# A change to a kernel

A Trainium2 kernel in raw Bass. Each change is traced through the code before it is run; then its result is given, and at the end why.

## The inputs

The reference program's inputs, by name, type and shape:

~~~text
L0_attn_x: float32 [16, 512, 128]
L0_attn_w_q: float32 [128, 128]
L0_attn_w_k: float32 [128, 32]
L0_attn_w_v: float32 [128, 32]
L0_attn_w_o: float32 [128, 128]
L0_ffn_Wr: float32 [8, 128]
L0_ffn_br: float32 [8]
L0_ffn_W1: float32 [8, 512, 128]
L0_ffn_b1: float32 [8, 512]
L0_ffn_W2: float32 [8, 128, 512]
L0_ffn_b2: float32 [8, 128]
L0_ffn_gamma: float32 [128]
L0_ffn_beta: float32 [128]
~~~

## The kernel

This version passes the check below. Parts that the changes do not touch are left out, as marked.

~~~python
import numpy as np
import concourse.bass as bass
from concourse import mybir
from contextlib import ExitStack
BATCH, SEQ, D = 16, 512, 128
HEADS, KV, HD = 16, 4, 8
REP = HEADS // KV
E, F = 8, 512
P = 128
T = SEQ // P
FC = F // P
QK = (HEADS + KV) * HD
QKV = QK + KV * HD
CAP, EPS, THETA = 50.0, 1e-5, 10000.0
TERMS = 8
ROWS = TERMS * HD
SLOT = 1024
MASKS = 7
SLOTS = 5
TILES = BATCH * T
PICKS = 2
NT = TILES * PICKS + E - 1
LAG, H_LAG = 4, 2
FIRST_MOE, LAST_MOE = 4, 12
PER_BATCH = 18
NSLOT = (LAST_MOE - FIRST_MOE) * PER_BATCH
assert NSLOT >= NT + LAG
X_RING, O_RING = 9, 4
LEAD = X_RING // 2
W_RING, W_LEAD = 4, 1
T_RING = 3
E_TILES = LAG + NSLOT + W_LEAD
ZERO_ROWS = 10
SCATTERS = TILES * PICKS // (FIRST_MOE * KV)
NEWTON = 11
# ... lines 36 to 46 left out
PLACE = diag_slots()
def build_program(nc, x, w_q, w_k, w_v, w_o, b1t, w1t, w2t, wrt, br, b2, gamma, beta, rope, out):
    f32 = mybir.dt.float32
    bf16 = mybir.dt.bfloat16
    i32 = mybir.dt.int32
    ALU = mybir.AluOpType
    ACT = mybir.ActivationFunctionType
    X = mybir.AxisListType.X
    ctx = ExitStack()
    with ctx:
        def sb(name, shape, dt=f32):
            return ctx.enter_context(nc.sbuf_tensor(name, shape, dt))
        def sem(name):
            return ctx.enter_context(nc.semaphore(name))
        rows_in = nc.dram_tensor("rows_in", [-(-(NSLOT + LEAD) // ZERO_ROWS) * ZERO_ROWS * P, D], f32).ap()
        rows_out = nc.dram_tensor("rows_out", [NSLOT * P, D], f32).ap()
# ... lines 63 to 73 left out
        cos2 = sb("cos2", [P, T, HD])
        sin2 = sb("sin2", [P, T, HD])
        ident = sb("ident", [P, P])
        ident_b = sb("ident_b", [P, P], bf16)
        before = sb("before", [P, P], bf16)
# ... lines 79 to 87 left out
        qk = sb("qk", [P, T, HEADS + KV, HD])
        qk_a = sb("qk_a", [P, T, HEADS + KV, HD])
        qk_b = sb("qk_b", [P, T, HEADS + KV, HD])
        ms = sb("ms", [P, T * (HEADS + KV)])
        rms = sb("rms", [P, T * (HEADS + KV)])
        rms_tmp = sb("rms_tmp", [P, T * (HEADS + KV)])
        parts = [sb(f"part{i}", [P, T, HEADS + KV, HD], bf16) for i in range(3)]
# ... lines 95 to 110 left out
        space = sb("space", [P, 3968])
        def cuts(of=space):
            at = [0]
            def cut(n, dt=f32):
                v = of[:, at[0]:at[0] + n]
                at[0] += n
                assert at[0] <= of.shape[1], at[0]
                return v if dt == f32 else v.bitcast(dt)
            return cut
# ... lines 120 to 152 left out
        ps_score = [ctx.enter_context(nc.psum_tensor(f"ps_score{i}", [P, SLOT], f32)) for i in range(2)]
        ps_y = ctx.enter_context(nc.psum_tensor("ps_y", [P, SEQ], f32))
        ps_misc = [ctx.enter_context(nc.psum_tensor(f"ps_misc{i}", [P, 512], f32)) for i in range(3)]
# ... lines 156 to 161 left out
        pro_lg_full, pro_lg_done = sem("pro_lg_full"), sem("pro_lg_done")
        route, gap_ready, gap_exp, slots_ready = sem("route"), sem("gap_ready"), sem("gap_exp"), sem("slots_ready")
        onehot_ready = sem("onehot_ready")
        scattered = [sem(f"scattered{i}") for i in range(2)]
        tile_e_ready = sem("tile_e_ready")
        ew_loaded = sem("ew_loaded")
        xn_ready = sem("xn_ready")
        misc_full, misc_free = sem("misc_full"), sem("misc_free")
        qk_ready, sq_ready = sem("qk_ready"), sem("sq_ready")
        ms_ready, rms_chain = sem("ms_ready"), sem("rms_chain")
        qkn_ready, rope_ready, rope_step = sem("qkn_ready"), sem("rope_ready"), sem("rope_step")
        rows_ready, split_ready = sem("rows_ready"), sem("split_ready")
        kT_half = sem("kT_half")
        score_full, score_free = sem("score_full"), sem("score_free")
        exp_done, mask_done = sem("exp_done"), sem("mask_done")
        pv_done, y_free = sem("pv_done"), sem("y_free")
        den_ready = sem("den_ready")
        xs_loaded = [sem(f"xs_loaded{i}") for i in range(X_RING)]
        w1_loaded = [sem(f"w1_loaded{i}") for i in range(W_RING)]
        o_ready = sem("o_ready")
        o_stored = [sem(f"o_stored{i}") for i in range(O_RING)]
        space_clear = sem("space_clear")
        gathered = [sem(f"gathered{i}") for i in range(2)]
        c_chain, combined = sem("c_chain"), sem("combined")
        out_stored = [sem(f"out_stored{i}") for i in range(2)]
        dve_tick, pool_tick = sem("dve_tick"), sem("pool_tick")
        def order(first, last, moe, comb):
            def s(g, k):
                return ("scores", g, k)
            steps = (
                (s(0, 0), s(0, 1), "slot", ("y_transpose_prev", 2), "normalise_x", "x_transpose", "slot", s(0, 2), s(0, 3),
                 ("pv_prev", 3), "slot", s(0, 4), ("qkv", 0), ("qkv", 1), "slot"),
                (s(1, 0), s(1, 1), "slot", ("qk_rms", 0), ("y_transpose_prev", 3), "slot", s(1, 2), s(1, 3), ("qk_rms", 1),
                 "slot", ("pv", 0), "slot", s(1, 4), ("qk_rms", 2), "slot"),
                (s(2, 0), s(2, 1), "slot", "y_tok_transpose_prev", ("split", 0), "slot", ("y_transpose", 0), s(2, 2), s(2, 3),
                 ("pv", 1), "slot", ("split", 1), s(2, 4), "slot", "out_proj_prev", ("k_transpose", 0), ("k_transpose", 1),
                 ("q_transpose", 0), "slot"),
                (s(3, 0), s(3, 1), "slot", ("y_transpose", 1), ("q_transpose", 1), "slot", ("q_transpose", 2), s(3, 2), s(3, 3),
                 ("pv", 2), "slot", ("q_transpose", 3), s(3, 4), "slot"))
            out = []
            for g in range(KV):
                for part in steps[g]:
                    if part != "slot" or moe:
                        out.append(part if isinstance(part, tuple) else (part,))
                if comb:
                    out.append(("combine", g))
            if first:
                out = [o for o in out if not o[0].endswith("_prev")]
            if last:
                out = [o for o in out if o[0] not in ("normalise_x", "x_transpose", "qkv", "qk_rms", "split", "k_transpose", "q_transpose")]
            return out
        MISC = ("y_transpose_prev", "y_transpose", "y_tok_transpose_prev", "out_proj_prev", "x_transpose", "qkv",
                "k_transpose", "q_transpose")
        PRE = 9 + 4
        FIRST_USES, MID_USES = (sum(o[0] in MISC for o in order(k, False, False, False)) for k in (True, False))
        SLOT_USES = 2
        LAST_USES = sum(o[0] in MISC for o in order(False, True, False, False))
        MOE_USES = MID_USES + SLOT_USES * PER_BATCH
        assert MID_USES % 3 == 0 and sum(o[0] == "slot" for o in order(False, False, True, False)) == PER_BATCH
        def misc_base(b):
            if not isinstance(b, int):
                return b * MOE_USES - (MOE_USES * FIRST_MOE - misc_base(FIRST_MOE))
            if b == 0:
                return PRE
            return PRE + FIRST_USES + MID_USES * (b - 1) + SLOT_USES * PER_BATCH * (min(max(b, FIRST_MOE), LAST_MOE) - FIRST_MOE)
        EARLY = [(0, k) for k in range(SLOTS)] + [(1, 0), (1, 1)]
        class Misc:
            def __init__(self, eng, b):
                self.eng, self.k = eng, 0
                self.base = 0 if b is None else misc_base(b)
                self.phase = self.base % 3 if isinstance(self.base, int) else misc_base(FIRST_MOE) % 3
            def fill(self):
                n = self.base + self.k
                if not isinstance(n, int) or n >= 3:
                    self.eng.wait_ge(misc_free, n - 2)
                bank = ps_misc[(self.phase + self.k) % 3]
                self.k += 1
                return bank
            def drain(self):
                bank = ps_misc[(self.phase + self.k) % 3]
                self.k += 1
                self.eng.wait_ge(misc_full, self.base + self.k)
                return bank
        block = ctx.enter_context(nc.Block())
        def batches(body):
            for b in range(FIRST_MOE):
                body(b, b % 2)
            yield
            for b in range(LAST_MOE, BATCH):
                body(b, b % 2)
            yield
        def kind(b):
            number = isinstance(b, int)
            return number and b == 0, number and b == BATCH - 1, not number, number and b >= LAST_MOE
        def moe_batches(eng, body):
            with eng.Fori(FIRST_MOE // 2, LAST_MOE // 2) as i:
                body(i * 2, 0)
                body(i * 2 + 1, 1)
        def slot_number(b, s):
            return b * PER_BATCH - (FIRST_MOE * PER_BATCH - s) if FIRST_MOE * PER_BATCH >= s else b * PER_BATCH + (s - FIRST_MOE * PER_BATCH)
        def rounds(b, par, ring):
            per_batch = 16 * PER_BATCH // ring
            return (b - par) * per_batch - FIRST_MOE * per_batch
        @block.sync
        def _(sp):
            def load(b, par):
                sp.dma_start(x_res[:, bass.ds(b * (T * D), T * D)].rearrange("p (t d) -> p t d", t=T),
                             x[bass.ds(b, 1), :, :].rearrange("o (t p) d -> p (o t) d", p=P)).then_inc(x_loaded[par], 16)
            for b in range(2):
                load(b, b)
            with sp.Fori(1, BATCH // 2) as i:
                for par in range(2):
                    sp.wait_ge(x_loaded[par], i * 16)
                    load(i * 2 + par, par)
            sp.wait_ge(zero_made, 1)
            span = P * ZERO_ROWS
            for n in range(rows_in.shape[0] // span):
                sp.dma_start(rows_in[n * span:(n + 1) * span, :].rearrange("(p r) d -> p (r d)", r=ZERO_ROWS),
                             zero_rows).then_inc(zeroed, 16)
            sp.wait_ge(scattered[0], 16 * TILES)
            sp.dma_start(w2_sb.rearrange("p (k d) -> p k d", d=D), w2t).then_inc(ew_loaded, 16)
            sp.wait_ge(space_clear, 1)
            for k in range(O_RING):
                sp.dma_start(rows_out[k * P:(k + 1) * P, :], o_row[k]).then_inc(o_stored[k], 16)
            for k in range(O_RING):
                sp.wait_ge(o_stored[k], 16)
            def load_rows(n, k):
                sp.dma_start(xs[k % X_RING], rows_in[bass.ds(n * P, P), :]).then_inc(xs_loaded[k % X_RING], 16)
            def load_w1(n, k):
                e = sp.value_load(tile_e[0:1, bass.ds(n + LAG, 1)], min_val=0, max_val=E - 1)
                sp.dma_start(w1_t[k % W_RING], w1t[:, bass.ds(e * F, F)]).then_inc(w1_loaded[k % W_RING], 16)
            sp.wait_ge(scattered[0], 16 * TILES)
            sp.wait_ge(scattered[1], 16 * TILES)
            for n in range(LEAD):
                load_rows(n, n)
            for n in range(-H_LAG, W_LEAD):
                load_w1(n, n)
            with sp.Fori(0, NSLOT // (2 * PER_BATCH)) as i:
                for k in range(2 * PER_BATCH):
                    n = i * (2 * PER_BATCH) + k
                    load_rows(n + LEAD, k + LEAD)
                    sp.wait_ge(o_ready, n + 1)
                    load_w1(n + W_LEAD, k + W_LEAD)
                    sp.dma_start(rows_out[bass.ds(n * P, P), :], o_row[k % O_RING]).then_inc(o_stored[k % O_RING], 16)
            for c in range(BATCH):
                sp.wait_ge(combined, c + 1)
                sp.dma_start(out[c].rearrange("(t p) d -> p t d", p=P),
                             fin[c % 2].rearrange("p (t d) -> p t d", t=T)).then_inc(out_stored[c % 2], 16)
            for par in range(2):
                sp.wait_ge(out_stored[par], 16 * (BATCH // 2))
        @block.gpsimd
        def _(pool):
# ... lines 314 to 321 left out
            nc.gpsimd.iota(slot_nr[:, :], pattern=[[1, E_TILES]], base=-LAG, channel_multiplier=0,
                           allow_small_or_imprecise_dtypes=True).then_inc(consts_made, 1)
            pool.wait_ge(consts_made, 9)
            for i in range(2):
                nc.gpsimd.memset(v_aug[i][:, :, :, HD:HD + 1], 1.0).then_inc(consts_made, 1)
            nc.gpsimd.affine_select(out=ident[:, :], in_=ident[:, :], compare_op=ALU.not_equal, fill=1.0, base=0,
                                    pattern=[[-1, P]], channel_multiplier=1).then_inc(consts_made, 1)
            nc.gpsimd.affine_select(out=before[:, :], in_=before[:, :], compare_op=ALU.is_gt, fill=0.0, base=0,
                                    pattern=[[1, P]], channel_multiplier=-1).then_inc(consts_made, 1)
            pool.wait_ge(consts_made, 13)
            nc.gpsimd.tensor_copy(ident_b[:, :], ident[:, :]).then_inc(consts_made, 1)
            for dst, src in ((w_qkv[:, 0:HEADS * HD], w_q), (w_qkv[:, HEADS * HD:QK], w_k), (w_qkv[:, QK:QKV], w_v),
# ... lines 334 to 339 left out
                             (gb[:, 1, :], beta.rearrange("(o e) -> o e", o=1).broadcast_to([P, D]))):
                pool.dma_start(dst, src).then_inc(w_loaded, 16)
            with pool.Fori(0, BATCH // 2) as i:
                for par in range(2):
                    b = i * 2 + par
                    pool.wait_ge(pro_xn, b * 4 + 4)
                    pool.sem_inc(pool_tick, 1)
                    nc.gpsimd.tensor_copy(xn_all[:, bass.ds(b * (T * D), T * D)],
                                          pro_xn_buf[par].rearrange("p t d -> p (t d)")).then_inc(pro_copied, 1)
            pool.wait_ge(w_loaded, 16 * 12)
            def mask(b, g, unit):
                pool.wait_ge(exp_done, (b * 4 + g) * 2 + (unit + 1))
                pool.sem_inc(pool_tick, 1)
                for s in (0, 1) if unit == 0 else (2, 3, 4):
# ... lines 354 to 360 left out
                    for part in blocks:
                        nc.gpsimd.affine_select(out=part, in_=part, compare_op=ALU.is_ge, fill=0.0, base=0,
                                                pattern=[[0, part.shape[1]], [1, P]], channel_multiplier=-1)\
                            .then_inc(mask_done, 1)
            def scatter(n):
                t, j = n // PICKS, n % PICKS
                pool.indirect_dma_start(rows_in, bass.IndirectOffsetOnAxis(ap=slot_i[:, j, t:t + 1], axis=0),
                                        xn_all[:, t * D:(t + 1) * D], None).then_inc(scattered[t // (TILES // 2)], 16)
            def gather(c, t):
                for j in range(PICKS):
                    pool.indirect_dma_start(picked[c % 2][:, t, j, :], None, rows_out,
                                            bass.IndirectOffsetOnAxis(ap=oslot_i[:, j, c * T + t:c * T + t + 1], axis=0))\
                        .then_inc(gathered[c % 2], 16)
            def body(b, par):
                first, last, moe, comb = kind(b)
                for g in range(KV):
                    if comb:
                        c = (b - LAST_MOE) * KV + g
                        if c == 0:
                            for k in range(O_RING):
                                pool.wait_ge(o_stored[k], 16 * (NSLOT // O_RING + 1))
                        if c >= 2:
                            pool.wait_ge(combined, c - 1)
                    for unit in range(2):
                        mask(b, g, unit)
                        if first and g == 0:
                            if unit == 0:
                                continue
                            pool.wait_ge(slots_ready, 1)
                            pool.wait_ge(zeroed, 16 * (rows_in.shape[0] // (P * ZERO_ROWS)))
                            pool.wait_ge(pro_copied, BATCH)
                            for n in range(SCATTERS):
                                scatter(n)
                        elif not moe and not comb:
                            for n in range(SCATTERS // 2):
                                scatter((b * KV + g) * SCATTERS + unit * (SCATTERS // 2) + n)
                        if comb:
                            for t in range(T // 2):
# ... lines 399 to 404 left out
        def _(act):
            def take_xT(b, par, first):
                act.wait_ge(pro_xT_full, b + 1)
                if not first:
                    act.wait_ge(pro_lg_full, b - 1)
                nc.scalar.activation(pro_xnT_buf[par], ps_score[par][:, 0:512], ACT.Copy).then_inc(pro_xT_done, 1)
            for b in range(2):
                take_xT(b, b, True)
            with act.Fori(1, BATCH // 2) as i:
                for par in range(2):
                    take_xT(i * 2 + par, par, False)
            def tanh(b, g, k):
                n = b * 4 + g
                act.wait_ge(score_full, n * SLOTS + (k + 1))
                if k == 0 and not (kind(b)[0] and g < 2):
                    act.wait_ge(pv_done, n - 1)
                nc.scalar.activation(probs[g % 2][:, k * SLOT:(k + 1) * SLOT], ps_score[(SLOTS * g + k) % 2][:, :],
                                     ACT.Tanh, scale=1.0 / (CAP * HD ** 0.5)).then_inc(score_free, 1)
            def exp(b, g, k0, k1):
                act.wait_ge(score_free, (b * 4 + g) * SLOTS + k1)
                v = probs[g % 2][:, k0 * SLOT:k1 * SLOT]
                nc.scalar.activation(v, v, ACT.Exp, scale=CAP).then_inc(exp_done, 1)
            def body(b, par):
                for g in range(KV):
                    if kind(b)[0] and g == 1:
                        act.wait_ge(zeroed, 16 * (rows_in.shape[0] // (P * ZERO_ROWS)))
                        act.wait_ge(gap_ready, 1)
                        nc.scalar.activation(gap_e, gap, ACT.Exp).then_inc(gap_exp, 1)
                        act.wait_ge(tile_e_ready, 1)
                    tanh(b, g, 0)
                    tanh(b, g, 1)
                    exp(b, g, 0, 2)
                    tanh(b, g, 2)
                    tanh(b, g, 3)
                    tanh(b, g, 4)
                    exp(b, g, 2, SLOTS)
            run = batches(body)
            next(run)
            moe_batches(act, body)
            next(run)
        @block.tensor
        def _(pe):
            pe.wait_ge(consts_made, 14)
            pe.wait_ge(w_loaded, 16 * 12)
            def pro_transpose(b, par, first):
                pe.wait_ge(pro_xn, b * 4 + 4)
                if not first:
                    pe.wait_ge(pro_xT_done, b - 1)
                for t in range(T):
                    last = nc.tensor.transpose(ps_score[par][:, t * P:(t + 1) * P], pro_xn_buf[par][:, t, :], ident[:, :])
                last.then_inc(pro_xT_full, 1)
            def logits(b, par, first):
                if not first:
                    pe.wait_ge(pro_lg_done, b - 1)
                pe.wait_ge(pro_xT_done, b + 1)
                for t in range(T):
                    last = nc.tensor.matmul(ps_score[par][:, 512 + t * E:512 + (t + 1) * E], pro_xnT_buf[par][:, t * P:(t + 1) * P],
                                            wr_sb[:, :], start=(t == 0), stop=True, skip_group_check=True)
                last.then_inc(pro_lg_full, 1)
# ... lines 464 to 476 left out
            def scores(b, g, par, k):
# ... lines 478 to 489 left out
                last.then_inc(score_full, 1)
            def pv(b, g, par):
                n = b * 4 + g
                pe.wait_ge(mask_done, n * MASKS + MASKS)
# ... lines 494 to 502 left out
            def four_transposes(bank, part):
                for t in range(T):
                    last = nc.tensor.transpose(bank[:, t * P:(t + 1) * P], part(t), ident[:, :])
                last.then_inc(misc_full, 1)
            def y_transpose(misc, b, g):
                pe.wait_ge(y_free, b * 4 + (g + 1))
                four_transposes(misc.fill(), lambda t: y_raw[g % 2][:, t * P:(t + 1) * P])
            def y_tok_transpose(misc, used):
                pe.wait_ge(misc_free, used)
                four_transposes(misc.fill(), lambda t: y_tok[:, t, :])
            def out_proj(misc, used):
                pe.wait_ge(misc_free, used)
                bank = misc.fill()
                for t in range(T):
                    last = nc.tensor.matmul(bank[:, t * P:(t + 1) * P], yT[:, t * P:(t + 1) * P], w_out[:, :],
                                            start=(t == 0), stop=True, skip_group_check=True)
                last.then_inc(misc_full, 1)
            def x_transpose(misc, b):
                pe.wait_ge(xn_ready, b * 4 + 4)
                four_transposes(misc.fill(), lambda t: xn[:, t, :])
            def qkv(misc, half, used):
                pe.wait_ge(misc_free, used)
                bank = misc.fill()
                for v in range(2):
                    t = 2 * half + v
                    last = nc.tensor.matmul(bank[:, v * QKV:(v + 1) * QKV], xnT[:, t * P:(t + 1) * P], w_qkv[:, :],
                                            start=(v == 0), stop=True, skip_group_check=True)
                last.then_inc(misc_full, 1)
            def k_transpose(misc, b, which):
                pe.wait_ge(rows_ready, b * 9 + 9)
                bank = misc.fill()[:, :].bitcast(bf16)
# ... lines 534 to 539 left out
                last.then_inc(misc_full, 1)
            def q_transpose(misc, t):
                bank = misc.fill()[:, :].bitcast(bf16)
                for j in range(HEADS // 2):
                    last = nc.tensor.transpose(bank[:, j * P:(j + 1) * P],
                                               q_rows[:, t, 2 * j:2 * j + 2, :, :].rearrange("p h r d -> p (h r d)"),
                                               ident_b[:, :])
                last.then_inc(misc_full, 1)
            def expert_of(n, ahead):
                return pe.value_load(tile_e[0:1, bass.ds(n + ahead, 1)], min_val=0, max_val=E - 1)
            def slot(misc, b, par, s, before_it):
                n, k = slot_number(b, s), par * PER_BATCH + s
                e_out = expert_of(n, 0)
                bank = misc.fill()
                pe.wait_ge(xs_loaded[k % X_RING], rounds(b, par, X_RING) + 16 * (k // X_RING + 1))
                nc.tensor.transpose(bank[:, 0:P], xs[k % X_RING], ident[:, :])
                pe.wait_ge(misc_free, before_it)
                for c in range(FC):
                    last = nc.tensor.matmul(bank[:, P:2 * P], hT[(k - LAG) % T_RING][:, c * P:(c + 1) * P],
                                            w2_sb[:, bass.ds(e_out * F + c * P, P)], start=False, stop=(c == FC - 1),
                                            skip_group_check=True)
                last.then_inc(misc_full, 1)
                bank = misc.fill()
                m = k - H_LAG
                pe.wait_ge(w1_loaded[m % W_RING], rounds(b, par, W_RING) + 16 * (m // W_RING + 1 + (m % W_RING >= W_RING - H_LAG)))
                for c in range(FC):
                    last = nc.tensor.matmul(bank[:, c * P:(c + 1) * P], w1_t[m % W_RING][:, c * P:(c + 1) * P],
                                            xsT[m % T_RING], start=(c == 0), stop=True, skip_group_check=True)
                last.then_inc(misc_full, 1)
# ... lines 569 to 574 left out
            for t in range(T):
                q_transpose(misc, t)
            pe.wait_ge(misc_free, 9)
            for g, k in EARLY:
                scores(0, g, 0, k)
# ... lines 580 to 584 left out
            last.then_inc(misc_full, 1)
            pe.wait_ge(misc_free, 10)
            bank = misc.fill()
            for e in range(E):
# ... lines 589 to 592 left out
            for half in range(2):
                bank = misc.fill()
                nc.tensor.matmul(bank[:, :].rearrange("p (e c) -> p e c", e=half_e), before[:, :],
                                 oh_b[:, half * half_e:(half + 1) * half_e, :], start=True, stop=False, skip_group_check=True)
                for v in range(half_e):
                    last = nc.tensor.matmul(bank[:, v * P:(v + 1) * P], tot_b[:, half * half_e + v, :], before[:, :],
                                            start=False, stop=True, skip_group_check=True)
                last.then_inc(misc_full, 1)
            def body(b, par):
                misc = Misc(pe, b)
                first, last, moe, comb = kind(b)
                if not first:
                    pe.wait_ge(misc_free, misc.base)
                s, ends = 0, [0, 0]
                for part, *a in order(first, last, moe, comb):
                    if part == "scores":
                        if not (first and (a[0], a[1]) in EARLY):
                            scores(b, a[0], par, a[1])
                    elif part == "pv":
                        pv(b, a[0], par)
                    elif part == "pv_prev":
                        pv(b - 1, a[0], 1 - par)
                    elif part in ("y_transpose", "y_transpose_prev"):
                        y_transpose(misc, b - (part != "y_transpose"), a[0])
                        if part == "y_transpose_prev":
                            y_used = misc.base + misc.k
                    elif part == "y_tok_transpose_prev":
                        y_tok_transpose(misc, y_used)
                        yT_used = misc.base + misc.k
                    elif part == "out_proj_prev":
                        out_proj(misc, yT_used)
                    elif part == "x_transpose":
                        x_transpose(misc, b + 1)
                        x_used = misc.base + misc.k
# ... lines 627 to 642 left out
            b = BATCH - 1
            misc = Misc(pe, b)
            misc.k = LAST_USES
            pv(b, KV - 1, 1)
            y_transpose(misc, b, 2)
            y_transpose(misc, b, 3)
            y_tok_transpose(misc, misc.base + misc.k)
            out_proj(misc, misc.base + misc.k)
        @block.vector
        def _(dve):
            V = nc.vector
            V.memset(zero_rows, 0.0).then_inc(zero_made, 1)
            def newton(sem_, base, a, y, tmp):
                def link(ins, k):
                    ins.then_inc(sem_, 1)
                    if k < NEWTON:
                        dve.wait_ge(sem_, base + k)
                link(V.tensor_scalar(tmp.bitcast(i32), a.bitcast(i32), 1, None, ALU.logical_shift_right), 1)
                link(V.tensor_scalar(y.bitcast(i32), tmp.bitcast(i32), -1.0, float(0x5f3759df), ALU.mult, ALU.add), 2)
                for n in range(3):
                    link(V.tensor_tensor(tmp, y, y, ALU.mult), 3 * n + 3)
                    link(V.scalar_tensor_tensor(tmp, tmp, -0.5, a, ALU.mult, ALU.mult), 3 * n + 4)
                    link(V.scalar_tensor_tensor(y, tmp, 1.5, y, ALU.add, ALU.mult), 3 * n + 5)
            def row_stats(b, par, count):
                dve.wait_ge(x_loaded[par], count)
                for t in range(T):
                    V.bn_stats(stats[par][:, t, :], x_res[:, bass.ds(b * (T * D) + t * D, D)]).then_inc(stat_done, 1)
            def mean_var(b, par):
                dve.wait_ge(stat_done, b * T + T)
                dve.sem_inc(dve_tick, 1)
                for t in range(T):
                    V.bn_aggr(mv_tmp[par][:, t, :], stats[par][:, t, :]).then_inc(aggr_done, 1)
                dve.wait_ge(aggr_done, b * T + T)
                V.tensor_copy(mv[:, bass.ds(b * T, T), :], mv_tmp[par][:, :, :]).then_inc(mv_ready, 1)
            row_stats(0, 0, 16)
# ... lines 678 to 684 left out
            dve.wait_ge(mv_ready, BATCH)
            V.tensor_scalar(ve, mv[:, :, 1], EPS, None, ALU.add).then_inc(ln_chain, 1)
            dve.wait_ge(ln_chain, 1)
            newton(ln_chain, 1, ve, rstd[:, :], nr_tmp)
            dve.wait_ge(ln_chain, 1 + NEWTON)
            def normalise(b, dst, done):
                for t in range(T):
                    V.tensor_scalar(dst[:, t, :], x_res[:, bass.ds(b * (T * D) + t * D, D)],
                                    mv[:, bass.ds(b * T + t, 1), 0], rstd[:, bass.ds(b * T + t, 1)],
                                    ALU.subtract, ALU.mult).then_inc(done, 1)
            def take_logits(b, par):
                dve.wait_ge(pro_lg_full, b + 1)
                V.tensor_tensor(lg[:, bass.ds(b * T, T), :],
                                ps_score[par][:, 512:512 + T * E].rearrange("p (t e) -> p t e", e=E),
                                br_sb[:, :].unsqueeze(1).broadcast_to([P, T, E]), ALU.add).then_inc(pro_lg_done, 1)
            dve.wait_ge(w_loaded, 16 * 12)
            dve.wait_ge(consts_made, 14)
# ... lines 702 to 712 left out
            def take(misc, dst):
                bank = misc.drain()
                V.tensor_copy(dst, bank[:, :]).then_inc(misc_free, 1)
            def take_qkv(misc, par, half):
                bank = misc.drain()[:, 0:2 * QKV].rearrange("p (u c) -> p u c", u=2)
                V.tensor_copy(qk[:, 2 * half:2 * half + 2, :, :].rearrange("p u h d -> p u (h d)"),
                              bank[:, :, 0:QK]).then_inc(qk_ready, 1)
                V.tensor_copy(v_aug[par][:, 2 * half:2 * half + 2, :, 0:HD],
                              bank[:, :, QK:QKV].rearrange("p u (g d) -> p u g d", g=KV)).then_inc(misc_free, 1)
            def qk_square(b):
                dve.wait_ge(qk_ready, 2 * b + 2)
                V.tensor_tensor(qk_a[:, :, :, :], qk[:, :, :, :], qk[:, :, :, :], ALU.mult).then_inc(sq_ready, 1)
                dve.wait_ge(sq_ready, b + 1)
                V.tensor_reduce(ms[:, :], qk_a[:, :, :, :].rearrange("p t h d -> p (t h) d"), X, ALU.add).then_inc(ms_ready, 1)
                dve.wait_ge(ms_ready, 2 * b + 1)
                V.tensor_scalar(ms[:, :], ms[:, :], 1.0 / HD, EPS, ALU.mult, ALU.add).then_inc(ms_ready, 1)
            def qk_root(b):
                dve.wait_ge(ms_ready, 2 * b + 2)
                newton(rms_chain, b * NEWTON, ms[:, :], rms[:, :], rms_tmp[:, :])
            def qk_rotate(b):
                dve.wait_ge(rms_chain, b * NEWTON + NEWTON)
                v = qk[:, :, :, :].rearrange("p t h d -> p (t h) d")
                V.tensor_tensor(v, v, rms[:, :].unsqueeze(2).broadcast_to([P, T * (HEADS + KV), HD]), ALU.mult).then_inc(qkn_ready, 1)
                dve.wait_ge(qkn_ready, b + 1)
                V.tensor_tensor(qk_a[:, :, :, :], qk[:, :, :, :],
                                cos2[:, :, :].unsqueeze(2).broadcast_to([P, T, HEADS + KV, HD]), ALU.mult).then_inc(rope_step, 1)
                for half in range(2):
                    o, s = HD // 2 * half, HD // 2 * (1 - half)
                    V.tensor_tensor(
                        qk_b[:, :, :, o:o + HD // 2],
                        qk[:, :, :, s:s + HD // 2],
                        sin2[:, :, o:o + HD // 2].unsqueeze(2).broadcast_to([P, T, HEADS + KV, HD // 2]), ALU.mult).then_inc(rope_step, 1)
                dve.wait_ge(rope_step, 3 * b + 3)
                V.tensor_tensor(qk_a[:, :, :, :], qk_a[:, :, :, :], qk_b[:, :, :, :], ALU.add).then_inc(rope_ready, 1)
            def split(b):
                dve.wait_ge(rope_ready, b + 1)
                V.tensor_copy(parts[0][:, :, :, :], qk_a[:, :, :, :]).then_inc(split_ready, 1)
                dve.wait_ge(split_ready, 4 * b + 1)
                V.tensor_tensor(qk_b[:, :, :, :], qk_a[:, :, :, :], parts[0][:, :, :, :], ALU.subtract).then_inc(split_ready, 1)
                dve.wait_ge(split_ready, 4 * b + 2)
                V.tensor_copy(parts[1][:, :, :, :], qk_b[:, :, :, :]).then_inc(split_ready, 1)
                dve.wait_ge(split_ready, 4 * b + 3)
                V.tensor_tensor(parts[2][:, :, :, :], qk_b[:, :, :, :], parts[1][:, :, :, :], ALU.subtract).then_inc(split_ready, 1)
            def lay_rows(b):
                dve.wait_ge(split_ready, 4 * b + 4)
                for n, part in enumerate(parts):
                    c = len(range(n, TERMS, 3))
                    for var in range(2):
                        V.tensor_copy(k_rows[:, :, :, var, n:TERMS:3, :],
                                      part[:, :, HEADS:HEADS + KV, :].unsqueeze(3).broadcast_to([P, T, KV, c, HD])).then_inc(rows_ready, 1)
                    c = min(3, TERMS - 3 * n)
                    V.tensor_copy(q_rows[:, :, :, 3 * n:3 * n + c, :],
                                  part[:, :, 0:HEADS, :].unsqueeze(3).broadcast_to([P, T, HEADS, c, HD])).then_inc(rows_ready, 1)
            qk_rms = (qk_square, qk_root, qk_rotate)
            def take_k(misc, par, which):
                bank = misc.drain()[:, :].bitcast(bf16).rearrange("p (u c) -> p u c", u=2)
                V.tensor_copy(kT[par][0:ROWS, 2 * which:2 * which + 2, 0, :], bank[0:ROWS]).then_inc(kT_half, 1)
                V.tensor_copy(kT[par][ROWS:P, 2 * which:2 * which + 2, 1, :], bank[ROWS:P]).then_inc(misc_free, 1)
            def take_q(misc, par, t):
                bank = misc.drain()[:, :].bitcast(bf16).rearrange("p (j c) -> p j c", c=P)
                V.tensor_copy(qT[par][:, :, t * P:(t + 1) * P], bank).then_inc(misc_free, 1)
            def take_y(b, g):
                dve.wait_ge(pv_done, b * 4 + (g + 1))
                V.tensor_copy(y_raw[g % 2][:, :], ps_y[:, :]).then_inc(y_free, 1)
            def normalise_y(misc, b, g):
                bank = misc.drain()[:, :].rearrange("p (th c) -> p th c", c=32)
                V.reciprocal(den[g % 2][:, :], bank[:, :, HD]).then_inc(den_ready, 1)
                dve.wait_ge(den_ready, b * 4 + (g + 1))
                V.tensor_tensor(
                    y_tok[:, :, g * REP * HD:(g + 1) * REP * HD].rearrange("p t (h d) -> p t h d", d=HD),
                    bank[:, :, 0:HD].rearrange("p (t h) d -> p t h d", t=T),
                    den[g % 2][:, :].rearrange("p (t h) -> p t h", t=T).unsqueeze(3).broadcast_to([P, T, REP, HD]),
                    ALU.mult).then_inc(misc_free, 1)
            def add_out(misc, b):
                bank = misc.drain()
                v = x_res[:, bass.ds(b * (T * D), T * D)]
                V.tensor_tensor(v, v, bank[:, :], ALU.add).then_inc(misc_free, 1)
            def expert_of(n, ahead):
                return dve.value_load(tile_e[0:1, bass.ds(n + ahead, 1)], min_val=0, max_val=E - 1)
            def slot(misc, b, par, s):
                n, k = slot_number(b, s), par * PER_BATCH + s
                e_out, e_hid = expert_of(n, 0), expert_of(n, LAG - H_LAG)
                bank = misc.drain()
                V.tensor_copy(xsT[k % T_RING], bank[:, 0:P])
                dve.wait_ge(o_stored[k % O_RING], rounds(b, par, O_RING) + 16 * (k // O_RING + 1))
                V.tensor_tensor(o_row[k % O_RING], bank[:, P:2 * P], b2_sb[:, bass.ds(e_out * D, D)], ALU.add).then_inc(misc_free, 1)
                dve.wait_ge(misc_free, misc.base + misc.k)
                V.tensor_tensor(o_row[k % O_RING], o_row[k % O_RING], xs[(k - LAG) % X_RING], ALU.add).then_inc(o_ready, 1)
                bank = misc.drain()
                for c in range(FC):
                    last = V.tensor_scalar(hT[(k - H_LAG) % T_RING][:, c * P:(c + 1) * P], bank[:, c * P:(c + 1) * P],
                                           b1_sb[:, bass.ds(e_hid * FC + c, 1)], 0.0, ALU.add, ALU.max)
                last.then_inc(misc_free, 1)
            C_CHAIN = 5 * T + 3 + NEWTON
            def combine(c):
                base = c * C_CHAIN
                at = [0]
                def link(*many):
                    for ins in many:
                        ins.then_inc(c_chain, 1)
                    at[0] += len(many)
                    dve.wait_ge(c_chain, base + at[0])
                got = picked[c % 2]
                dve.wait_ge(gathered[c % 2], 16 * T * PICKS * (c // 2 + 1))
# ... lines 817 to 822 left out
                link(V.tensor_scalar(c_ve, c_mv[:, :, 1], EPS, None, ALU.add))
                newton(c_chain, base + at[0], c_ve, c_rstd, c_tmp)
                at[0] += NEWTON
                dve.wait_ge(c_chain, base + at[0])
                link(*[V.tensor_scalar(u[:, t, :], u[:, t, :], c_mv[:, t, 0:1], c_rstd[:, t:t + 1], ALU.subtract, ALU.mult) for t in range(T)])
                for k, op in ((0, ALU.mult), (1, ALU.add)):
                    link(V.tensor_tensor(u[:, :, :], u[:, :, :], gb[:, k, :].unsqueeze(1).broadcast_to([P, T, D]), op))
                if c >= 2:
                    dve.wait_ge(out_stored[c % 2], 16 * (c // 2))
                V.tensor_tensor(fin[c % 2], u.rearrange("p t d -> p (t d)"), x_res[:, c * T * D:(c + 1) * T * D],
                                ALU.add).then_inc(combined, 1)
                dve.wait_ge(combined, c + 1)
                assert at[0] == C_CHAIN, at[0]
            misc = Misc(dve, None)
            dve.wait_ge(pro_xT_full, BATCH)
            dve.wait_ge(pro_copied, BATCH)
            normalise(0, xn, xn_ready)
            take(misc, xnT[:, :])
            take_qkv(misc, 0, 0)
            take_qkv(misc, 0, 1)
            for stage in qk_rms:
                stage(0)
            split(0)
            lay_rows(0)
            take_k(misc, 0, 0)
            take_k(misc, 0, 1)
            for t in range(T):
                take_q(misc, 0, t)
            steps = [0]
            def link(ins):
                ins.then_inc(route, 1)
                steps[0] += 1
                dve.wait_ge(route, steps[0])
            dve.wait_ge(pro_lg_done, BATCH)
            by_e = [P, TILES, E]
            rev = rev_e[:, :].unsqueeze(1).broadcast_to(by_e)
            logits = lg
            for j in range(PICKS):
                link(V.tensor_reduce(m12[:, j, :], logits, X, ALU.max))
                link(V.tensor_tensor(r_tmp, logits, m12[:, j, :].unsqueeze(2).broadcast_to(by_e), ALU.is_equal))
                link(V.tensor_tensor(r_tmp, r_tmp, rev, ALU.mult))
                link(V.tensor_reduce(r_idx, r_tmp, X, ALU.max))
                link(V.tensor_tensor(oh[:, j, :, :], rev, r_idx.unsqueeze(2).broadcast_to(by_e), ALU.is_equal))
                V.tensor_copy(oh_b[:, :, j * TILES:(j + 1) * TILES], oh[:, j, :, :].rearrange("p t e -> p e t")).then_inc(onehot_ready, 1)
                if j == 0:
# ... lines 868 to 871 left out
            bank = misc.drain()
            V.tensor_copy(tot_b, bank[:, 0:E].unsqueeze(2).broadcast_to([P, E, P])).then_inc(misc_free, 1)
            bank = misc.drain()
            V.tensor_scalar(cnt_i, bank[:, 0:E], float(P - 1), None, ALU.add).then_inc(misc_free, 1)
            dve.wait_ge(misc_free, 11)
            link(V.tensor_scalar(cnt_i, cnt_i, 7, None, ALU.logical_shift_right))
            link(V.tensor_copy(nt, cnt_i))
# ... lines 879 to 886 left out
            for half in range(2):
                bank = misc.drain()
                hv = slice(half * E // 2, (half + 1) * E // 2)
                V.tensor_tensor(rank[:, hv, :], bank[:, :].rearrange("p (e c) -> p e c", e=E // 2),
                                start[:, hv].unsqueeze(2).broadcast_to([P, E // 2, P]), ALU.add).then_inc(misc_free, 1)
            dve.wait_ge(misc_free, PRE)
            link(V.tensor_tensor(rank, rank, oh_b, ALU.mult))
            link(V.tensor_reduce(slot_f, rank.rearrange("p e c -> p c e"), X, ALU.add))
# ... lines 895 to 901 left out
            def body(b, par):
# ... lines 903 to 908 left out
                for part, *a in order(first, last, moe, comb):
                    if part == "pv":
                        take_y(b, a[0])
                    elif part == "pv_prev":
                        take_y(b - 1, a[0])
                    elif part in ("y_transpose", "y_transpose_prev"):
                        normalise_y(misc, b - (part != "y_transpose"), a[0])
                    elif part == "y_tok_transpose_prev":
                        take(misc, yT[:, :])
                    elif part == "out_proj_prev":
                        add_out(misc, b - 1)
                    elif part == "normalise_x":
                        normalise(b + 1, xn, xn_ready)
                    elif part == "x_transpose":
                        take(misc, xnT[:, :])
                    elif part == "qkv":
                        take_qkv(misc, 1 - par, a[0])
                    elif part == "qk_rms":
                        qk_rms[a[0]](b + 1)
                    elif part == "split":
                        split(b + 1) if a[0] == 0 else lay_rows(b + 1)
                    elif part == "k_transpose":
                        take_k(misc, 1 - par, a[0])
                    elif part == "q_transpose":
                        take_q(misc, 1 - par, a[0])
                    elif part == "slot":
                        slot(misc, b, par, s)
                        s += 1
                    elif part == "combine":
                        c = (b - LAST_MOE) * KV + a[0] - 1
                        if c >= 0:
                            combine(c)
                    if first and part == "pv" and a[0] == 0:
                        dve.wait_ge(gap_exp, 1)
                        link(V.tensor_scalar(weight[:, 0, :], gap_e, 1.0, None, ALU.add))
                        link(V.reciprocal(weight[:, 0, :], weight[:, 0, :]))
                        link(V.tensor_tensor(weight[:, 1, :], gap_e, weight[:, 0, :], ALU.mult))
            run = batches(body)
            next(run)
# ... lines 948 to 956 left out
            add_out(misc, b)
            dve.wait_ge(misc_free, misc.base + misc.k)
            combine(BATCH - 1)
def kernel(**inputs):
# ... lines 961 to 979 left out
    args = {n: nc.dram_tensor(f"in_{n}", a.shape, mybir.dt.from_np(a.dtype), kind="ExternalInput").ap() for n, a in laid.items()}
    out = nc.dram_tensor("out_0", (BATCH, SEQ, D), mybir.dt.float32, kind="ExternalOutput").ap()
# ... lines 982 to 985 left out
~~~

## The check

Each version is built for the chip and then run in the instruction-level simulator with its race detector on. The run must end, and the outputs must be finite and agree with the reference within bounds. A version can fail by a data race, a semaphore race, a deadlock, NaN or inf, wrong values, a read of memory that it has not written, or a refusal by the build. The simulator fills memory that was never written with NaN and refuses most reads of bytes that still belong to an earlier tile.

## Change 1, to the kernel above

~~~diff
--- before.py
+++ after.py
@@ -171,7 +171,7 @@
         ms_ready, rms_chain = sem("ms_ready"), sem("rms_chain")
         qkn_ready, rope_ready, rope_step = sem("qkn_ready"), sem("rope_ready"), sem("rope_step")
         rows_ready, split_ready = sem("rows_ready"), sem("split_ready")
-        kT_half = sem("kT_half")
+        kT_half, kq_ready = sem("kT_half"), sem("kq_ready")
         score_full, score_free = sem("score_full"), sem("score_free")
         exp_done, mask_done = sem("exp_done"), sem("mask_done")
         pv_done, y_free = sem("pv_done"), sem("y_free")
@@ -189,15 +189,14 @@
             def s(g, k):
                 return ("scores", g, k)
             steps = (
-                (s(0, 0), s(0, 1), "slot", ("y_transpose_prev", 2), "normalise_x", "x_transpose", "slot", s(0, 2), s(0, 3),
+                ("normalise_x", s(0, 0), s(0, 1), "slot", ("y_transpose_prev", 2), "slot", "x_transpose", s(0, 2), s(0, 3), "slot",
                  ("pv_prev", 3), "slot", s(0, 4), ("qkv", 0), ("qkv", 1), "slot"),
-                (s(1, 0), s(1, 1), "slot", ("qk_rms", 0), ("y_transpose_prev", 3), "slot", s(1, 2), s(1, 3), ("qk_rms", 1),
-                 "slot", ("pv", 0), "slot", s(1, 4), ("qk_rms", 2), "slot"),
-                (s(2, 0), s(2, 1), "slot", "y_tok_transpose_prev", ("split", 0), "slot", ("y_transpose", 0), s(2, 2), s(2, 3),
-                 ("pv", 1), "slot", ("split", 1), s(2, 4), "slot", "out_proj_prev", ("k_transpose", 0), ("k_transpose", 1),
-                 ("q_transpose", 0), "slot"),
-                (s(3, 0), s(3, 1), "slot", ("y_transpose", 1), ("q_transpose", 1), "slot", ("q_transpose", 2), s(3, 2), s(3, 3),
-                 ("pv", 2), "slot", ("q_transpose", 3), s(3, 4), "slot"))
+                (s(1, 0), s(1, 1), ("qk_rms", 0), "slot", ("y_transpose_prev", 3), "slot", s(1, 2), s(1, 3), ("qk_rms", 1), "slot",
+                 ("pv", 0), ("qk_rms", 2), "slot", s(1, 4), ("qk_rms", 3), "slot"),
+                (s(2, 0), s(2, 1), ("qk_rms", 4), "slot", "y_tok_transpose_prev", ("split", 0), "slot", s(2, 2), s(2, 3),
+                 ("split", 1), "slot", ("y_transpose", 0), ("pv", 1), ("split", 2), "slot", "out_proj_prev", s(2, 4), ("split", 3)),
+                (s(3, 0), s(3, 1), ("k_transpose", 0), "slot", ("k_transpose", 1), s(3, 2), s(3, 3), ("q_transpose", 0), "slot",
+                 ("y_transpose", 1), ("q_transpose", 1), ("pv", 2), "slot", ("q_transpose", 2), ("q_transpose", 3), s(3, 4), "slot"))
             out = []
             for g in range(KV):
                 for part in steps[g]:
@@ -602,7 +601,7 @@
                 misc = Misc(pe, b)
                 first, last, moe, comb = kind(b)
                 if not first:
-                    pe.wait_ge(misc_free, misc.base)
+                    pe.wait_ge(kq_ready, b)
                 s, ends = 0, [0, 0]
                 for part, *a in order(first, last, moe, comb):
                     if part == "scores":
@@ -652,17 +651,21 @@
         def _(dve):
             V = nc.vector
             V.memset(zero_rows, 0.0).then_inc(zero_made, 1)
-            def newton(sem_, base, a, y, tmp):
-                def link(ins, k):
-                    ins.then_inc(sem_, 1)
-                    if k < NEWTON:
-                        dve.wait_ge(sem_, base + k)
-                link(V.tensor_scalar(tmp.bitcast(i32), a.bitcast(i32), 1, None, ALU.logical_shift_right), 1)
-                link(V.tensor_scalar(y.bitcast(i32), tmp.bitcast(i32), -1.0, float(0x5f3759df), ALU.mult, ALU.add), 2)
-                for n in range(3):
-                    link(V.tensor_tensor(tmp, y, y, ALU.mult), 3 * n + 3)
-                    link(V.scalar_tensor_tensor(tmp, tmp, -0.5, a, ALU.mult, ALU.mult), 3 * n + 4)
-                    link(V.scalar_tensor_tensor(y, tmp, 1.5, y, ALU.add, ALU.mult), 3 * n + 5)
+            def newton(sem_, base, a, y, tmp, parts=(0, 1)):
+                def step(n):
+                    for k, ins in enumerate((lambda: V.tensor_tensor(tmp, y, y, ALU.mult),
+                                             lambda: V.scalar_tensor_tensor(tmp, tmp, -0.5, a, ALU.mult, ALU.mult),
+                                             lambda: V.scalar_tensor_tensor(y, tmp, 1.5, y, ALU.add, ALU.mult))):
+                        dve.wait_ge(sem_, base + 3 * n + k + 2)
+                        ins().then_inc(sem_, 1)
+                if 0 in parts:
+                    V.tensor_scalar(tmp.bitcast(i32), a.bitcast(i32), 1, None, ALU.logical_shift_right).then_inc(sem_, 1)
+                    dve.wait_ge(sem_, base + 1)
+                    V.tensor_scalar(y.bitcast(i32), tmp.bitcast(i32), -1.0, float(0x5f3759df), ALU.mult, ALU.add).then_inc(sem_, 1)
+                    step(0)
+                if 1 in parts:
+                    step(1)
+                    step(2)
             def row_stats(b, par, count):
                 dve.wait_ge(x_loaded[par], count)
                 for t in range(T):
@@ -726,36 +729,40 @@
                 V.tensor_reduce(ms[:, :], qk_a[:, :, :, :].rearrange("p t h d -> p (t h) d"), X, ALU.add).then_inc(ms_ready, 1)
                 dve.wait_ge(ms_ready, 2 * b + 1)
                 V.tensor_scalar(ms[:, :], ms[:, :], 1.0 / HD, EPS, ALU.mult, ALU.add).then_inc(ms_ready, 1)
-            def qk_root(b):
+            def qk_root(b, parts):
                 dve.wait_ge(ms_ready, 2 * b + 2)
-                newton(rms_chain, b * NEWTON, ms[:, :], rms[:, :], rms_tmp[:, :])
-            def qk_rotate(b):
+                newton(rms_chain, b * NEWTON, ms[:, :], rms[:, :], rms_tmp[:, :], parts)
+            by_head = [P, T, HEADS + KV, HD]
+            def qk_scale(b):
                 dve.wait_ge(rms_chain, b * NEWTON + NEWTON)
                 v = qk[:, :, :, :].rearrange("p t h d -> p (t h) d")
                 V.tensor_tensor(v, v, rms[:, :].unsqueeze(2).broadcast_to([P, T * (HEADS + KV), HD]), ALU.mult).then_inc(qkn_ready, 1)
                 dve.wait_ge(qkn_ready, b + 1)
-                V.tensor_tensor(qk_a[:, :, :, :], qk[:, :, :, :],
-                                cos2[:, :, :].unsqueeze(2).broadcast_to([P, T, HEADS + KV, HD]), ALU.mult).then_inc(rope_step, 1)
+                V.tensor_tensor(qk_a[:, :, :, :], qk[:, :, :, :], cos2[:, :, :].unsqueeze(2).broadcast_to(by_head),
+                                ALU.mult).then_inc(rope_step, 1)
+            def qk_rotate(b):
                 for half in range(2):
                     o, s = HD // 2 * half, HD // 2 * (1 - half)
-                    V.tensor_tensor(
-                        qk_b[:, :, :, o:o + HD // 2],
-                        qk[:, :, :, s:s + HD // 2],
-                        sin2[:, :, o:o + HD // 2].unsqueeze(2).broadcast_to([P, T, HEADS + KV, HD // 2]), ALU.mult).then_inc(rope_step, 1)
+                    V.tensor_tensor(qk_b[:, :, :, o:o + HD // 2], qk[:, :, :, s:s + HD // 2],
+                                    sin2[:, :, o:o + HD // 2].unsqueeze(2).broadcast_to([P, T, HEADS + KV, HD // 2]),
+                                    ALU.mult).then_inc(rope_step, 1)
                 dve.wait_ge(rope_step, 3 * b + 3)
                 V.tensor_tensor(qk_a[:, :, :, :], qk_a[:, :, :, :], qk_b[:, :, :, :], ALU.add).then_inc(rope_ready, 1)
-            def split(b):
+            qk_rms = (qk_square, lambda b: qk_root(b, (0,)), lambda b: qk_root(b, (1,)), qk_scale, qk_rotate)
+            def split_first(b):
                 dve.wait_ge(rope_ready, b + 1)
                 V.tensor_copy(parts[0][:, :, :, :], qk_a[:, :, :, :]).then_inc(split_ready, 1)
                 dve.wait_ge(split_ready, 4 * b + 1)
                 V.tensor_tensor(qk_b[:, :, :, :], qk_a[:, :, :, :], parts[0][:, :, :, :], ALU.subtract).then_inc(split_ready, 1)
+            def split_rest(b):
                 dve.wait_ge(split_ready, 4 * b + 2)
                 V.tensor_copy(parts[1][:, :, :, :], qk_b[:, :, :, :]).then_inc(split_ready, 1)
                 dve.wait_ge(split_ready, 4 * b + 3)
                 V.tensor_tensor(parts[2][:, :, :, :], qk_b[:, :, :, :], parts[1][:, :, :, :], ALU.subtract).then_inc(split_ready, 1)
-            def lay_rows(b):
-                dve.wait_ge(split_ready, 4 * b + 4)
-                for n, part in enumerate(parts):
+            def lay_rows(b, which):
+                dve.wait_ge(split_ready, 4 * b + (4 if 2 in which else 3))
+                for n in which:
+                    part = parts[n]
                     c = len(range(n, TERMS, 3))
                     for var in range(2):
                         V.tensor_copy(k_rows[:, :, :, var, n:TERMS:3, :],
@@ -763,7 +770,7 @@
                     c = min(3, TERMS - 3 * n)
                     V.tensor_copy(q_rows[:, :, :, 3 * n:3 * n + c, :],
                                   part[:, :, 0:HEADS, :].unsqueeze(3).broadcast_to([P, T, HEADS, c, HD])).then_inc(rows_ready, 1)
-            qk_rms = (qk_square, qk_root, qk_rotate)
+            split = (split_first, split_rest, lambda b: lay_rows(b, (0, 1)), lambda b: lay_rows(b, (2,)))
             def take_k(misc, par, which):
                 bank = misc.drain()[:, :].bitcast(bf16).rearrange("p (u c) -> p u c", u=2)
                 V.tensor_copy(kT[par][0:ROWS, 2 * which:2 * which + 2, 0, :], bank[0:ROWS]).then_inc(kT_half, 1)
@@ -840,10 +847,8 @@
             take(misc, xnT[:, :])
             take_qkv(misc, 0, 0)
             take_qkv(misc, 0, 1)
-            for stage in qk_rms:
+            for stage in qk_rms + split:
                 stage(0)
-            split(0)
-            lay_rows(0)
             take_k(misc, 0, 0)
             take_k(misc, 0, 1)
             for t in range(T):
@@ -926,11 +931,14 @@
                     elif part == "qk_rms":
                         qk_rms[a[0]](b + 1)
                     elif part == "split":
-                        split(b + 1) if a[0] == 0 else lay_rows(b + 1)
+                        split[a[0]](b + 1)
                     elif part == "k_transpose":
                         take_k(misc, 1 - par, a[0])
                     elif part == "q_transpose":
                         take_q(misc, 1 - par, a[0])
+                        if a[0] == T - 1:
+                            dve.wait_ge(misc_free, misc.base + misc.k)
+                            dve.sem_inc(kq_ready, 1)
                     elif part == "slot":
                         slot(misc, b, par, s)
                         s += 1
~~~

### Trace

1. Hunks in order.
 - A semaphore `kq_ready` is added.
 - `order()` rearranges parts and slots in all four groups; `qk_rms` gets indices 0 to 4 and `split` 0 to 3.
 - PE `body` swaps `pe.wait_ge(misc_free, misc.base)` for `pe.wait_ge(kq_ready, b)`.
 - `newton` gains `parts`, touching `tmp`, `y` and its chain semaphore.
 - `qk_root`, `qk_rotate`, `split` and `lay_rows` are cut into stages over `ms`, `rms`, `qk`, `qk_a`, `qk_b`, `parts`, `k_rows`, `q_rows`.
 - The prologue loops over `qk_rms + split`.
 - The vector body dispatches `split[a[0]]` and, after `q_transpose` 3, waits on `misc_free` and increments `kq_ready`.

2. Slot count. The new groups hold 5 (g0), 5 (g1), 4 (g2) and 4 (g3) slots, which is 18 = `PER_BATCH`, so the assert holds. Misc uses for a middle batch: y_transpose_prev 2, y_transpose 2, y_tok 1, out_proj 1, x_transpose 1, qkv 2, k 2, q 4 = 15, divisible by 3. The first batch drops 4 uses and has 11; the last has 6. All are as before, so `misc_base` and the bank phases keep their values. PE and vector both walk `order()`, so fills and drains pair one to one.

3. `newton`. Part 0 issues two instructions, then `step(0)` waits at `base + 2`, `base + 3`, `base + 4`. `step(1)` waits at 5, 6, 7 and `step(2)` at 8, 9, 10. The increments total 2 + 9 = 11 = `NEWTON`. When part 1 runs slots later, its first wait `base + 5` covers the last write of `y` in part 0. Between the parts, printed slot code writes none of `ms`, `rms`, `rms_tmp`. With default `parts=(0, 1)` the `ln_chain` and `c_chain` callers get the same chain, and each caller still waits for the eleventh increment.

4. Does the parameter `parts` hide the bf16 list `parts`? Inside `newton` and `qk_root` it is a tuple used only for membership. `split_first`, `split_rest` and `lay_rows` have no such parameter and see the outer list. `split` is a tuple before the prologue and body use it. Names resolve.

5. Rope. `qk_scale` increments `rope_step` once and `qk_rotate` twice, so `3 * b + 3` is met by exactly these. `qk_rotate` reads `qk` with no wait of its own; its writer was waited for by `dve.wait_ge(qkn_ready, b + 1)` earlier on the same engine. `qk_b` is rewritten only after the previous batch's `lay_rows` waited for `split_ready` at its fourth increment. The next `take_qkv` writes `qk` a batch later, after the `rope_step` wait.

6. Rows. `lay_rows(b, (0, 1))` waits for `4 * b + 3`. The third increment is the write of `parts[1]`, and the fourth instruction is issued only after a wait for three, so it cannot stand in for an earlier one. `lay_rows(b, (2,))` waits for 4, covering `parts[2]`. `rows_ready` rises by 6 then 3, the 9 that `k_transpose` expects. `split` 3 ends g2 and `k_transpose` 0 is in g3, before every `q_transpose`. The preceding batch's transposes of `k_rows` and `q_rows` were drained before these writes.

7. The `normalise_x` move. It now opens the batch and overwrites `xn`. Could `x_transpose` still be reading it? That transpose ran in the batch before, and the vector engine drained its bank through `misc_full`. PE waits for `xn_ready` at `(b + 1) * 4 + 4`. `x_res` of b + 1 is not what `add_out(b - 1)` writes.

8. Attention order. `y_transpose` 0 stays after `y_tok_transpose_prev`, so `normalise_y(b, 0)` writes `y_tok` after the old tokens were drained. `pv` 1 precedes `s(3, 0)`, whose tanh waits `pv_done >= 4b + 2`; `pv` 0 precedes group 2; `pv_prev` 3 precedes group 1 and both `qkv` parts, so `v_aug[1 - par]` is free for writing. `pv` 2 in g3 precedes the next batch, whose tanh(0) needs it. Each `take_y` comes before its `y_transpose` on the vector engine. `y_raw[0]` is rewritten by `take_y(b, 2)` after `y_transpose` 0 was drained. No cycle appears among PE, scalar, pool and vector.

9. `kq_ready` values. Body 0 ends with 1 and PE body 1 waits for 1; body 7 gives 8 for body 8; body 14 gives 15 for body 15, which drops `q_transpose` and increments nothing. Body b cannot produce b + 1 before PE passes its wait and issues `q_transpose`, so each wait has one set of increments behind it. The increment follows `dve.wait_ge(misc_free, misc.base + misc.k)`, which equals all drains so far. The Trainium skill's PSUM page warns that a sequencer increment alone does not signal completion of dispatched work; here the wait on engine-attached increments precedes it. All `take_k`, `take_q` and `take_qkv` increments on `misc_free` are therefore in, so kT, qT and `v_aug` are covered as far as before. No printed line waits on `kT_half`.

10. What goes with the removed wait? Only the final slot (s = 17) of an MoE batch, drains base - 2 and base - 1, follows `q_transpose` 3. Could the next batch read hT or xsT from slots 16 and 17 too early? Slot s reads what slot s - 2 made. The line passing `before_it` is left out, so test without it. Slot 0 first fills n = base, waiting for `misc_free >= base - 2`: slot 16 is complete. Slot 0 uses base and base + 1, `y_transpose_prev` uses base + 2, and slot 1 fills n = base + 3, waiting for `base + 1`: slot 17 is complete. Thus `fill` itself orders both operands.

11. Other users of the removed wait: the banks are guarded by `fill`; `y_transpose_prev` by `y_free`; `qkv`, `y_tok_transpose` and `out_proj` by explicit `misc_free` values; the rows of `xs` by `xs_loaded`. Bodies 4 and 12 cross the loop edges with the same counts, and `b` is already used in register waits elsewhere.

12. Weighing. No fault was met. The riskiest new access is slot 1's hT and xsT read across the batch edge, closed by `self.eng.wait_ge(misc_free, n - 2)` with n = base + 3. The residual doubt is in the omitted lines around `before_it` and `kT_half`. The forecast is a pass.

Verdict before the run: it passes the check (chance of passing: 87 in 100).

### Result

The version failed with a data race.

~~~text
RaceCondition: Single-core race (core 0)
WRITE(space) without proper synchronization with prior op WRITE(space) which is DVE instruction #2079, but this WRITE is only synchronized with DVE instructions through #2078. The current op is SDMA packets on SWDGE queue 0 (qPoolDynamic) engines 0,1,2,3,4,5,6,7,8,9,10,11,12,13,14,15 (#143 on engine 0).
Prior Instruction I-12502 : DVE TensorScalarPtr out=[dt.float32@space_set+384:[[3968, 128], [1, 128]]] in=[dt.float32@ps_misc2_set:[[512, 128], [1, 128]], dt.float32@b1_sb_set:R[DVE_tmp_12507][[32, 128], [1, 1]], 0] op0=AluOpType.add reverse0=False op1=AluOpType.max reverse1=False apply_transpose=False is_tensor_scalar_addr=False is_scalar_tensor_tensor=False is_tensor_tensor_scan=False negate_second_output=False 
Current Instruction I-2101 :  PL DMACopy out=[dt.float32@space_set+384:[[3968, 128], [1, 128]]] in=[dt.float32@rows_out_set:[[128, 18432], [1, 128]], dt.int32@oslot_i_set+65:[[128, 128], [1, 1]], R[Pool_last_index_2099]] queue=qPoolDynamic mode=Copy oob_is_err=True cce_op=AluOpType.bypass single_packet=False ant_dge_precooked=False  update:S[gathered0]+=16
~~~

## Trying a fix

The prior write is DVE's last `tensor_scalar` into `hT[0]` of `space`; the current one is the Pool gather for c = 0, t = 1, j = 1 (`oslot_i` offset 65), at the same offset 384. Number 143 is the last slot: k = 35, (35 - 2) % 3 = 0, and drain 476 uses bank 2, as printed. Its `hT` write follows `o_ready`, so the `o_stored` waits miss it. Formerly PE's wait for `misc_base(12)` = 13 + 11 + 165 + 288 = 477 ordered batch 12's scores, `exp_done` and hence the gather behind it. `pe.wait_ge(kq_ready, b)` stops at `q_transpose` 3, before slot 17. Pool needs that count before its first gather. Waiting there keeps PE's early start; later gathers follow on Pool, and batches 4 to 11 gather nothing.

~~~diff
--- before.py
+++ after.py
@@ -379,4 +379,5 @@
                             for k in range(O_RING):
                                 pool.wait_ge(o_stored[k], 16 * (NSLOT // O_RING + 1))
+                            pool.wait_ge(misc_free, misc_base(b))
                         if c >= 2:
                             pool.wait_ge(combined, c - 1)
~~~

The 477th `misc_free` increment sits on the last `hT` write, so the gathers then follow it, and also PE's last reads of `hT` and `xsT`. Batch 11 needs no Pool work of batch 12, so no cycle arises. Later increments come from the same vector engine in order, as PE's `fill` waits already rely on. The remaining risk is another tile in `space`, or a left-out line, that leaned on the removed PE wait. Chance of passing: 88 in 100.

The patched version passed the check.

The run confirms the order; the patched version was not run on a chip. It cures the fault. The wait stands before `mask(b, g, unit)`, so it keeps batch 12's first masks as well as its first gathers from overlapping that slot's tail. Not "DVE's last `tensor_scalar`": the source `ps_misc2_set:[[512, 128], [1, 128]]` starts at column 0, so the write is chunk c = 0. "Number 143" is the slot, NSLOT - 1, not the message's `#143 on engine 0`, which belongs to the gather.

## Why change 1 failed

A semaphore covers only work done before its increment: `o_ready` rises on the residual add, ahead of all four `hT` chunks. What protected them was `pe.wait_ge(misc_free, misc.base)`, passed on through `score_full`, `score_free`, `exp_done` and `mask`. By the Trainium skill's architecture page, unsynchronised access to shared memory is a real hazard. On a chip a late `hT` write could overwrite gathered rows (not run).

The trace in hindsight. Steps 10 and 11 went wrong. Step 10 asked "What goes with the removed wait?" but tested only PE's own operands `hT` and `xsT`. Step 11, "Other users of the removed wait", again listed only what PE reads or fills. Both assumed that the wait served only the engine it stood on.

Step 11's line that bodies 4 and 12 "cross the loop edges with the same counts" passed over the failing place: batch 12 is where `space` changes from slot buffers to gather buffers. `gather` prints no wait, and before it `body` prints for these batches only `o_stored`, `combined` for c >= 2 and the `exp_done` wait in `mask`. In `slot`, `o_ready` visibly precedes the `hT` loop, and `order` puts a "slot" after `("q_transpose", 3)`. Those lines show the gap in the ordering; the layout of `space` is in left-out lines, and it is the message that shows `hT` and the gather buffer at one offset.

Step 10's finding for PE stands. Step 12 named slot 1's `hT` and `xsT` read as the riskiest new access and put the remaining doubt in omitted lines; the access that failed was the pool's gather into `space` for c = 0, t = 1, j = 1.

To carry over. When a wait is replaced by an earlier signal, list the work between the two signals and follow the old wait through every later semaphore to other engines, especially where a scratch buffer changes its use. A semaphore on a slot's output row does not cover writes the slot makes after it.
